# A change to a kernel

A Trainium2 kernel in Tile. Each change is traced through the code before it is run; then its result is given, and at the end why.

## The inputs

From the reference program:

~~~python
kernel_name = 'mk_recurrent_d2_jaxref_r4_5bc175'
~~~

The reference program's inputs, by name, type and shape:

~~~text
L0_attn_x: float32 [4, 1024, 256]
L0_attn_Wz: float32 [256, 256]
L0_attn_bz: float32 [256]
L0_attn_Wh: float32 [256, 256]
L0_attn_bh: float32 [256]
L0_ffn_gate_weight: float32 [16, 256]
L0_ffn_e_bias: float32 [16]
L0_ffn_gate_proj: float32 [16, 128, 256]
L0_ffn_up_proj: float32 [16, 128, 256]
L0_ffn_down_proj: float32 [16, 256, 128]
L1_attn_theta: float32 [16, 16]
L1_attn_W_c: float32 [256, 256]
L1_attn_b_c: float32 [256]
L1_ffn_router_w: float32 [16, 256]
L1_ffn_correction_bias: float32 [16]
L1_ffn_gate_w: float32 [16, 256, 64]
L1_ffn_up_w: float32 [16, 256, 64]
L1_ffn_down_w: float32 [16, 64, 256]
L1_ffn_shared_gate_w: float32 [512, 256]
L1_ffn_shared_up_w: float32 [512, 256]
L1_ffn_shared_down_w: float32 [256, 512]
~~~

## The kernel

This version passes the check below. Parts that the changes do not touch are left out, as marked.

~~~python
from contextlib import ExitStack, contextmanager
import concourse.bass as bass
from concourse.bass_types import dram_disjoint_views
import concourse.tile as tile
from concourse import mybir
from concourse.masks import make_identity
from concourse._compat import with_exitstack
F32 = mybir.dt.float32
F16 = mybir.dt.float16
I32 = mybir.dt.int32
AF = mybir.ActivationFunctionType
ALU = mybir.AluOpType
AX = mybir.AxisListType
P = 128
B, S, D = 4, 1024, 256
NT = S // P
KC = D // P
# ... lines 18 to 30 stand in the diff
    return -(-most // QUAD) * QUAD
EPS = 1e-5
BIG = 1e30
TWO_PI_NORMED = (6.28125, 0.0019353071795864769)
TWO_PI_ANY = (6.28125, 0.00193500518798828125, 3.0199159819567e-07)
INV_2PI = 0.15915494309189535
MARK = P / 2 + 0.5
PIECE = 1.0
PAIR, ATTEND, SHARE, ROUTED = 0.81, 1.7, 2.6, 2.5
GATHER = 5.1
# ... lines 41 to 43 left out
def two_layer_kernel(
    ctx: ExitStack,
    tc: tile.TileContext,
    x: bass.AP,
    wzh: bass.AP,
    b_zh: bass.AP,
    r0w: bass.AP,
    r0b: bass.AP,
    w0: bass.AP,
    theta: bass.AP,
    wc: bass.AP,
    bc: bass.AP,
    r1w: bass.AP,
    r1b: bass.AP,
    w1: bass.AP,
    gus1w: bass.AP,
    ds1w: bass.AP,
    out: bass.AP,
):
    nc = tc.nc
    const = ctx.enter_context(tc.tile_pool(name="const", bufs=1))
    wpool = ctx.enter_context(tc.tile_pool(name="wpool", bufs=1))
    xpool = ctx.enter_context(tc.tile_pool(name="xpool", bufs=1))
    work = ctx.enter_context(tc.tile_pool(name="work", bufs=2))
    small = ctx.enter_context(tc.tile_pool(name="small", bufs=2))
    psum = ctx.enter_context(tc.tile_pool(name="psum", bufs=2, space=bass.MemoryType.PSUM))
    side = ["mm"]
    def bank(tag, bufs):
        tag = side[0] if tag == "side" else tag
        return psum.tile([P, 512], F32, tag=tag, name=tag, bufs=bufs)
# ... lines 74 to 83 stand in the diff
    nc.sync.dma_start(out=r0w_sb, in_=r0w)
    r0b_sb = const.tile([P, E], F32, tag="r0b", name="r0b_sb")
    nc.sync.dma_start(out=r0b_sb, in_=r0b.partition_broadcast(P))
    wzh_sb = const.tile([P, KC, 2 * D], F32, tag="wzh", name="wzh_sb")
    nc.sync.dma_start(out=wzh_sb, in_=wzh)
    bzh_sb = const.tile([P, 2 * KC], F32, tag="bzh", name="bzh_sb")
    nc.sync.dma_start(out=bzh_sb, in_=b_zh)
    th_sb = const.tile([P, KC], F32, tag="theta", name="th_sb")
    nc.sync.dma_start(out=th_sb, in_=theta)
    wc_sb = const.tile([P, KC, D], F32, tag="wc", name="wc_sb")
    nc.sync.dma_start(out=wc_sb, in_=wc)
    bc_sb = const.tile([P, D], F32, tag="bc", name="bc_sb")
    nc.sync.dma_start(out=bc_sb, in_=bc.partition_broadcast(P))
    r1w_sb = const.tile([P, KC, E], F32, tag="r1w", name="r1w_sb")
    nc.sync.dma_start(out=r1w_sb, in_=r1w)
    r1b_sb = const.tile([P, E], F32, tag="r1b", name="r1b_sb")
    nc.sync.dma_start(out=r1b_sb, in_=r1b.partition_broadcast(P))
    ident = const.tile([P, P], F32, tag="ident", name="ident")
    make_identity(nc, ident)
    runs = {}
    for n in (G, E):
        m = const.tile([P, 2 * NT, n], F32, tag=f"run{n}", name=f"run{n}")
# ... lines 106 to 108 left out
    ones = const.tile([P, P], F32, tag="ones", name="ones")
    nc.gpsimd.memset(ones, 1.0)
    before_ = const.tile([P, P], F32, tag="before", name="before_")
    nc.gpsimd.memset(before_, 1.0)
    nc.gpsimd.affine_select(
        out=before_, in_=before_, compare_op=ALU.is_gt, fill=0.0, base=0, pattern=[[1, P]], channel_multiplier=-1
    )
# ... lines 116 to 121 stand in the diff
    nc.vector.tensor_scalar(hb_sb, bzh_sb, 0.5, None, ALU.mult)
    b21_sb = const.tile([P, 2 * KC], F32, tag="b21", name="b21_sb")
    nc.vector.tensor_scalar(b21_sb, bzh_sb, 2.0, 1.0, ALU.mult, ALU.add)
    half = const.tile([P, 1], F32, tag="half", name="half")
    nc.gpsimd.memset(half, 0.5)
    def cos_reduced(dst, src, tmp, parts):
        nc.vector.tensor_scalar(tmp, src, INV_2PI, MAGIC, ALU.mult, ALU.add)
# ... lines 129 to 131 left out
        at = src
        for part in parts:
            nc.vector.scalar_tensor_tensor(dst, tmp, -part, at, ALU.mult, ALU.add)
            at = dst
            yield
        nc.vector.scalar_tensor_tensor(dst, dst, -1.0, dst, ALU.mult, ALU.max)
    cth_tmp = const.tile([P, KC], F32, tag="cth_tmp", name="cth_tmp")
    cth = const.tile([P, KC], F32, tag="cth", name="cth")
# ... lines 140 to 190 stand in the diff
        flat = "p t n -> p (t n)"
        gt = small.tile(shape, F32, tag=f"gt{n}", name=f"gt{n}", bufs=1)
        nc.vector.tensor_tensor(gt, v, least.to_broadcast(shape), ALU.is_gt)
        eq = small.tile(shape, F32, tag=f"eq{n}", name=f"eq{n}", bufs=1)
        nc.vector.tensor_tensor(eq, v, least.to_broadcast(shape), ALU.is_equal)
# ... lines 196 to 198 left out
        nc.vector.tensor_reduce(above, gt, AX.X, ALU.add)
        place = small.tile(shape, F32, tag=f"place{n}", name=f"place{n}", bufs=1)
# ... lines 201 to 205 left out
        nc.vector.tensor_tensor(place, place, above.to_broadcast(shape), ALU.add)
        nc.vector.scalar_tensor_tensor(
            eq.rearrange(flat), place.rearrange(flat), float(quota), eq.rearrange(flat), ALU.is_le, ALU.mult
# ... lines 209 to 211 left out
    def two_of_four(v, tag):
        m = v.shape[1] // 4
# ... lines 214 to 229 left out
    def route(xnTs, rw, rb, masked_low, tag):
        nt = len(xnTs) * NT
        shape = [P, nt, E]
        flat = "p t e -> p (t e)"
        lg = bank(tag, 2)
        for i, xnT in enumerate(xnTs):
# ... lines 236 to 257 left out
        _, least = two_of_four(gs.rearrange(gflat), "g")
# ... lines 259 to 274 left out
        top = small.tile([P, nt, 8], F32, tag="top", name="top", bufs=1)
# ... lines 276 to 290 left out
    def places(em, g, unit, step, tag):
        nt = em.shape[1]
        nu = slot_tiles(nt * P, unit) * P // unit
        shape = [P, nt, E]
# ... lines 295 to 323 left out
        base = small.tile([P, E, 1], F32, tag="base", name="base", bufs=1)
# ... lines 325 to 329 left out
        nc.vector.tensor_tensor(upto, upto, base.to_broadcast([P, E, nt]), ALU.add)
        pos = small.tile(shape, F32, tag=f"eq{E}", name="pos", bufs=1)
# ... lines 332 to 337 left out
        top = small.tile([P, nt, 8], F32, tag="slot", name="slot", bufs=1)
        for c in range(nt):
            nc.vector.max(top[:, c, :], pos[:, c, :])
            if c % NT == NT - 1:
                yield PIECE
        mark = top[:, :, 0:TOPK]
        yield PIECE
        rest = small.tile([P, nt, TOPK], F32, tag="ptile", name="ptile", bufs=1)
        nc.vector.tensor_scalar(rest, mark, 1.0 / P, MAGIC, ALU.mult, ALU.add)
        nc.vector.tensor_scalar(rest, rest, MAGIC, 1.0 - QUAD * P, ALU.subtract, ALU.mult)
        nc.vector.scalar_tensor_tensor(rest, mark, float(QUAD), rest, ALU.mult, ALU.add)
        quad = small.tile([P, nt, TOPK], F32, tag="pin", name="pin", bufs=1)
        nc.vector.tensor_scalar(quad, mark, 1.0 / (QUAD * P), 0.5 / QUAD - 0.75, ALU.mult, ALU.add)
        nc.vector.tensor_scalar(quad, quad, MAGIC, None, ALU.add)
        nc.vector.tensor_scalar(quad, quad, MAGIC, float(QUAD * P - QUAD), ALU.subtract, ALU.mult)
        row = small.tile([P, nt, TOPK], I32, tag=f"row{g}", name="row", bufs=1)
        nc.vector.scalar_tensor_tensor(row, quad, QUAD * P - 1.0 - QUAD * MARK, rest, ALU.add, ALU.add)
# ... lines 355 to 361 stand in the diff
                count0[0:1, t : t + n].unsqueeze(2).to_broadcast([1, n, E]),
                ALU.is_le,
            )
            nc.vector.tensor_reduce(expert[:, t : t + n, :], done, AX.X, ALU.add)
        of_unit = small.tile([1, nu], I32, tag=f"of_unit{g}", name="of_unit", bufs=1)
        nc.vector.tensor_scalar(of_unit, expert[:, :, 0], float(E - 1), float(step), ALU.min, ALU.mult)
        return row, top, of_unit
    def weights_by_slot(comb, top, pos, g):
        nt = comb.shape[1]
        w = small.tile([P, nt, TOPK], F32, tag=f"wk{g}", name="wk", bufs=1)
        for i in range(0, nt, NS):
# ... lines 373 to 379 stand in the diff
                top[:, ts, 0:TOPK].unsqueeze(3).to_broadcast(shape),
                ALU.is_equal,
            )
            yield PIECE
            nc.vector.tensor_tensor(hit, hit, comb[:, ts, :].unsqueeze(2).to_broadcast(shape), ALU.mult)
            nc.vector.tensor_reduce(w[:, ts, :].unsqueeze(3), hit, AX.X, ALU.add)
        return w
    def twice_silu(dst, t, v):
        nc.scalar.activation(t, v, AF.Tanh, scale=0.5)
        nc.vector.scalar_tensor_tensor(dst, t, 1.0, v, ALU.add, ALU.mult)
    def offset(table, engine, u, cache, most):
        if u not in cache:
            n = min(8, table.shape[1] - u)
            _, values = nc.values_load_multi_w_load_instructions(
# ... lines 394 to 397 left out
                skip_runtime_bounds_check_because="the kernel holds it to the last expert's",
            )
            for i, v in enumerate(values):
                cache[u + i] = v
# ... lines 402 to 409 stand in the diff
    def gru(xnT, b, tags=("mm", "mm")):
        hT = work.tile([P, KC, S], F32, tag="big_a", name="hT", bufs=1)
        for q in range(NQ):
            cols = slice(q * TB, (q + 1) * TB)
            for c in range(KC):
                pk, pp = bank(tags[0], 2), bank(tags[1], 2)
                for ps, c0 in ((pk, c * P), (pp, D + c * P)):
                    for kc in range(KC):
                        nc.tensor.matmul(
                            ps,
                            lhsT=wzh_sb[:, kc, c0 : c0 + P],
                            rhs=xnT[:, kc, cols],
# ... lines 422 to 425 left out
                co = work.tile([P, TB], F32, tag="sg", name="co", bufs=4)
                tg = work.tile([P, TB], F32, tag="act", name="tg", bufs=4)
                v1 = work.tile([P, TB], F32, tag="sg", name="v1", bufs=4)
                nc.scalar.activation(co, pk, AF.Tanh, bias=hb_sb[:, c : c + 1], scale=0.5)
                nc.scalar.activation(tg, pp, AF.Tanh, bias=hb_sb[:, KC + c : KC + c + 1], scale=0.5)
                yield PIECE
                nc.scalar.activation(v1, pp, AF.Identity, bias=b21_sb[:, KC + c : KC + c + 1], scale=2.0)
                nc.scalar.activation(co, co, AF.Identity, bias=half, scale=-0.5)
# ... lines 434 to 437 left out
                before = -1.0 if q == 0 else hT[:, c, q * TB - 1 : q * TB]
                nc.vector.tensor_tensor_scan(hT[:, c, cols], co, tg, before, ALU.mult, ALU.add)
                yield PIECE
            hr = work.tile([P, NS, D], F32, tag="o", name="hr", bufs=OB)
            for s0 in range(0, NS, 2):
                tp = bank(tags[s0 // 2 % 2], 2)
                for s in (s0, s0 + 1):
                    t = q * NS + s
                    for kc in range(KC):
                        at = (s - s0) * D + kc * P
                        nc.tensor.transpose(tp[:, at : at + P], hT[:, kc, t * P : (t + 1) * P], ident)
# ... lines 449 to 465 stand in the diff
        offsets, loaded, made = {}, {}, {}
        expert = lambda t: offset(of_tile, mybir.EngineType.PE, t, offsets, (E - 1) * WE)
        def turn(j):
            if j % per == 0:
                xs = work.tile([P, QUAD, D], F32, tag="q", name="xs", bufs=QB)
                nc.sync.dma_start(out=xs, in_=by_quads(rows_in[g])[j // per])
                loaded[j // per] = xs
            xs = loaded[j // per]
            tp = bank("tp", 2)
            for i in range(2):
                for kc in range(KC):
                    at = (i * KC + kc) * P
                    nc.tensor.transpose(
                        tp[:, at : at + P], xs[:, j % per * 2 + i, kc * P : (kc + 1) * P], ident
                    )
            xT = work.tile([P, 2, KC, P], F32, tag="act", name="xT", bufs=4)
            nc.scalar.copy(xT.rearrange("p i k t -> p (i k t)"), tp)
            return xT
        def hidden(j, xT):
            ps = bank("gu", 2)
# ... lines 486 to 501 left out
        def turn_hidden(h):
            tp = bank("tp", 2)
# ... lines 504 to 508 left out
        def down(j, hT):
            ps = bank("acc", 2)
# ... lines 511 to 518 left out
            if j % per == 0:
                made[j // per] = work.tile([P, QUAD, D], F32, tag="o", name="o", bufs=OB)
# ... lines 521 to 529 left out
        for j in range(-2, n + 1):
# ... lines 531 to 533 left out
            if 0 <= j + 1 < n:
                h[j + 1] = hidden(j + 1, xT.pop(j + 1))
            yield
            if 0 <= j < n:
                hT[j] = turn_hidden(h.pop(j))
            yield
            if 0 <= j - 1:
                down(j - 1, hT.pop(j - 1))
            yield
    def gathered(r, g, row, c):
        for k in range(TOPK):
            nc.gpsimd.indirect_dma_start(
                out=r[:, k, :],
                out_offset=None,
                in_=rows_out[g],
                in_offset=bass.IndirectOffsetOnAxis(ap=row[:, c, k : k + 1], axis=0),
            )
    def silu_twice_rows(y):
        for s in range(0, NS, 2):
            t = work.tile([P, 2, D], F32, tag="t", name="t", bufs=1)
# ... lines 554 to 560 stand in the diff
                late.pop()()
            last = yield from ahead.pop(0)()
            if last:
                late.append(last)
        for first, second in pieces:
            first()
# ... lines 567 to 573 stand in the diff
        if late:
            late.pop()()
    def gated0(g, i, b, row, w):
        def piece(q, s):
            c = i * NT + q * NS + s
            at = {}
            def first():
                if s == 0:
# ... lines 582 to 588 stand in the diff
            def second():
                xs, hr, y = half0[q]
                r = at["r"]
                nc.scalar.activation(y[:, s, :], r[:, 0, :], AF.Identity, scale=w[:, c, 0:1])
                for k in range(1, TOPK):
                    nc.vector.scalar_tensor_tensor(
                        y[:, s, :], r[:, k, :], w[:, c, k : k + 1], y[:, s, :], ALU.mult, ALU.add
                    )
                yield PIECE
                if s == NS - 1:
                    yield from silu_twice_rows(y)
# ... lines 600 to 605 stand in the diff
            return first, second
        half0 = {}
        yield from lagged(piece(q, s) for q in range(NQ) for s in range(NS))
# ... lines 609 to 615 stand in the diff
        return xnTs, row, (yield from weights_by_slot(normalized(comb), top, em, g)), of_tile
# ... lines 617 to 623 stand in the diff
                next(steps)
        except StopIteration as end:
            return end.value
    def together(*steps):
        while not all(other.done for other in steps):
            clock[0] += PIECE
            for other in steps:
                other.advance(clock[0])
# ... lines 632 to 638 left out
    class Beside:
        def __init__(self, steps, pace=1.0):
            self.steps, self.due, self.done, self.pace = steps, None, False, pace
        def advance(self, now):
            if self.due is None:
                self.due = now
            while not self.done and self.due <= now:
                pause = next(self.steps, None)
                if pause is None:
                    self.done = True
                else:
                    self.due = max(self.due, now - PIECE) + pause * self.pace
        def finish(self):
            self.done = True
            return all_of(self.steps)
    clock = [0.0]
    def run(steps, us, beside=(), until=None):
        for i, _ in enumerate(steps, 1):
            clock[0] += us
            for other in beside:
                with behind():
                    other.advance(clock[0])
            if i == until:
                break
    normed = nc.dram_tensor("normed", (B, S, D), F32).ap()
    normedT = nc.dram_tensor("normedT", (B, P, KC * S), F32).ap()
    attended = nc.dram_tensor("attended", (B, S, D), F32).ap()
# ... lines 666 to 686 stand in the diff
            yield PIECE
        xnT = work.tile([P, KC, S], F32, tag="xnT", name="xnT", bufs=3)
        nc.sync.dma_start(out=xnT.rearrange("p k s -> p (k s)"), in_=normedT[b])
# ... lines 690 to 696 stand in the diff
            nc.scalar.activation(projT[:, kc, :], projT[:, kc, :], AF.Sin, bias=half_pi, scale=-1.0)
        yield PIECE
# ... lines 699 to 705 stand in the diff
                for kc in range(KC):
                    nc.tensor.matmul(
                        ps[:, i * D : (i + 1) * D],
                        lhsT=projT[:, kc, (c + i) * P : (c + i + 1) * P],
                        rhs=wc_sb[:, kc, :],
# ... lines 711 to 717 stand in the diff
        _, projT, val = ready[b]
        den = small.tile([P, NT, NQ], F32, tag="den", name="den")
        blocks = []
        for q in range(NQ):
            cols = slice(q * TB, (q + 1) * TB)
            av = [bank("acc", 2) for _ in range(NS // 2)]
            def score(t):
                ps = bank("mm", 2)
                for kc in range(KC):
                    nc.tensor.matmul(
                        ps,
# ... lines 729 to 733 left out
                es = work.tile([P, TB], F32, tag="act", name="es", bufs=4)
                nc.scalar.activation(es, ps, AF.Exp, scale=0.25, accum_out=den[:, t, q : q + 1])
# ... lines 736 to 747 left out
            for t in range(NT):
# ... lines 749 to 755 left out
            sv = work.tile([P, NS, D], F32, tag="o", name="sv", bufs=OB)
            for s in range(0, NS, 2):
# ... lines 758 to 760 left out
                else:
                    nc.scalar.copy(to, av[s // 2])
            blocks.append(sv)
            yield
        rden = small.tile([P, NT], F32, tag="rden", name="rden")
        nc.vector.tensor_tensor(rden, den[:, :, 0], den[:, :, 1], ALU.add)
        nc.vector.reciprocal(rden, rden)
        for q in range(NQ):
            for s in range(NS):
                sv = blocks[q][:, s, :]
                c = q * NS + s
                nc.vector.scalar_tensor_tensor(sv, sv, rden[:, c : c + 1], bc_sb, ALU.mult, ALU.add)
            nc.sync.dma_start(out=halves(attended, b)[:, q * NS : (q + 1) * NS, :], in_=blocks[q])
    NSH = 512 // P
    def share(b):
        xnT = ready[b][0]
        for q in range(NQ):
            xr = xnT[:, :, q * TB : (q + 1) * TB]
            ys = [bank("acc", 2) for _ in range(NS // 2)]
            def hidden(j):
                g, u = bank("mm", 2), bank("gu", 2)
                for ps, w in ((g, s1_sb[:, 0]), (u, s1_sb[:, 1])):
                    for kc in range(KC):
                        nc.tensor.matmul(
                            ps,
# ... lines 786 to 790 left out
                sg = work.tile([P, TB], F32, tag="sg", name="sg", bufs=4)
                h = work.tile([P, TB], F32, tag="act", name="act", bufs=4)
# ... lines 793 to 811 left out
                last = (j, h)
                yield
            down(*last)
            o = work.tile([P, NS, D], F32, tag="o", name="ysh", bufs=OB)
            for s in range(0, NS, 2):
                nc.scalar.mul(o[:, s : s + 2, :].rearrange("p s d -> p (s d)"), ys[s // 2], 0.5)
            nc.scalar.dma_start(out=halves(shared, b)[:, q * NS : (q + 1) * NS, :], in_=o)
# ... lines 819 to 832 stand in the diff
                for kc in range(KC):
                    for i in range(2):
                        at = (kc * 2 + i) * P
                        nc.tensor.transpose(tp[:, at : at + P], xs[:, 2 * u + i, kc * P : (kc + 1) * P], ident)
                to = xT[:, :, u * 2 * P : (u + 1) * 2 * P]
                of = tp.rearrange("p (k t) -> p k t", k=KC)
                if u:
# ... lines 840 to 845 stand in the diff
            for u in range(2):
                cols = slice(u * 2 * P, (u + 1) * 2 * P)
                for kc in range(KC):
                    nc.tensor.matmul(
                        ps[:, cols],
                        lhsT=we[:, u, kc * P : (kc + 1) * P],
# ... lines 852 to 855 left out
            t = work.tile([P, QUAD * P], F32, tag="sg", name="t1", bufs=4)
            h = work.tile([P, QUAD * P], F32, tag="act", name="h1", bufs=4)
            twice_silu(h[I1:P, :], t[0:I1, :], ps[0:I1, :])
            nc.vector.tensor_tensor(h[I1:P, :], h[I1:P, :], ps[I1:P, :], ALU.mult)
            return h, we
        def down(j, h, we):
            o = work.tile([P, QUAD, D], F32, tag="o", name="o1", bufs=OB)
            for u in range(2):
                ps = bank("acc", 2)
                for i in range(2):
                    at = (2 * u + i) * P
                    nc.tensor.matmul(
                        ps[:, i * D : (i + 1) * D],
                        lhsT=h[I1:P, at : at + P],
                        rhs=we[I1:P, u, KC * P :],
                        start=True,
                        stop=True,
                    )
                to = o[:, 2 * u : 2 * u + 2, :].rearrange("p i d -> p (i d)")
                if u:
# ... lines 876 to 882 stand in the diff
                xT[j + 1] = fetch(j + 1)
            if 0 <= j < nq:
                h[j] = hidden(*xT.pop(j))
            yield
            if 0 <= j - 1:
# ... lines 888 to 902 stand in the diff
                for k in range(TOPK):
                    nc.vector.scalar_tensor_tensor(
                        y[:, s, :], r[:, k, :], w[:, c, k : k + 1], y[:, s, :], ALU.mult, ALU.add
                    )
                yield PIECE
                if s == NS - 1:
                    xs = load_half(x1, b, q, "g", GB)
                    yield from silu_twice_rows(y)
                    nc.vector.scalar_tensor_tensor(y, y, 0.5, av, ALU.mult, ALU.mult)
                    yield PIECE
                    nc.vector.tensor_tensor(xs, xs, y, ALU.add)
# ... lines 914 to 922 stand in the diff
        hs[b] = [load_half(x, b, q, *(("r", RB) if (b, q) in ((1, 0), (2, 0), (2, 1)) else ())) for q in range(NQ)]
    routed = [all_of(prep0(0, hs))]
    all_of(gru(routed[0][0][0], 0, ("gu", "acc")))
    for i in range(4):
# ... lines 927 to 936 stand in the diff
        yield from gru(routed[2][0][0], 3)
    def combine0(g):
        while g not in stored:
# ... lines 940 to 956 stand in the diff
    ready, routed1 = {}, []
    starting = Beside(start_last())
# ... lines 959 to 980 stand in the diff
        run(attend(b), ATTEND, [combined, routing, last_routing] if b else [combined, routing])
        if b == 0:
            together(routing)
        preparing = Beside(prep1(b + 1, "side"))
        run(share(b), SHARE, [combined, last_routing, preparing])
        together(preparing)
    together(combined, last_routing)
    run(attend(2), ATTEND)
    rest = share(2)
    run(rest, SHARE, until=2 * NSH + 1)
    run(experts1(routed1[2]), ROUTED)
    gating = Beside(then(*(gated1(b) for b in range(B))), 0.8)
    preparing = Beside(prep1(3, "side"))
    run(rest, SHARE, [gating, preparing])
    together(preparing)
    run(attend(3), ATTEND, [gating])
    run(share(3), SHARE, [gating])
    together(gating)
def _rows(a):
    return a.reshape(-1, P, *a.shape[1:]).swapaxes(0, 1)
def _laid_out(i, np):
# ... lines 1002 to 1004 left out
    return {
# ... lines 1006 to 1010 left out
        "w0": np.concatenate(
# ... lines 1012 to 1019 left out
            axis=1,
# ... lines 1021 to 1035 left out
def kernel(**inputs):
# ... lines 1037 to 1041 left out
    for name, a in _laid_out({k: np.asarray(v) for k, v in inputs.items()}, np).items():
        a = np.ascontiguousarray(a)
        arrays[f"in_{name}_dram"] = a
        args.append(
            nc.dram_tensor(f"in_{name}_dram", a.shape, mybir.dt.from_np(a.dtype), kind="ExternalInput").ap()
        )
    args.append(nc.dram_tensor("out_dram", (B, S, D), F32, kind="ExternalOutput").ap())
# ... lines 1049 to 1052 left out
~~~

## The check

Each version is built for the chip and then run in the instruction-level simulator with its race detector on. The run must end, and the outputs must be finite and agree with the reference within bounds. A version can fail by a data race, a semaphore race, a deadlock, NaN or inf, wrong values, a read of memory that it has not written, or a refusal by the build. The simulator fills memory that was never written with NaN and refuses most reads of bytes that still belong to an earlier tile. Tile gives a tile its slot at its first write; tiles of one tag take their slots in the order in which the code first writes them, while other ready work may be reordered; a deadlock over slots is found when the kernel is built.

## Change 1, to the kernel above

~~~diff
--- before.py
+++ after.py
@@ -18,13 +18,14 @@
 TB = 512
 NQ = S // TB
 NS = TB // P
-XB, GB, RB, QB, OB = 5, 3, 3, 3, 3
+XB, GB, RB, QB, OB = 5, 4, 3, 3, 3
 E, G = 16, 4
 TOPK = 4
 GROUPS0 = ((0,), (1, 2), (3,))
 QUAD = 4
 UNIT1 = 2 * P
 I1 = 64
+INFO = 5
 WE = 3 * D
 def slot_tiles(n, unit):
     most = (n * TOPK // unit + E - 1) * unit // P
@@ -74,10 +75,11 @@
     def halves(dram, b):
         return dram[b].rearrange("(c p) d -> p c d", p=P)
     def load_half(dram, b, q, tag="x", bufs=XB):
-        pool = work if tag in "ry" else xpool
-        t = pool.tile([P, NS, D], F32, tag=tag, name=f"{tag}_half", bufs=bufs)
-        nc.sync.dma_start(out=t, in_=halves(dram, b)[:, q * NS : (q + 1) * NS, :])
-        return t
+        pool = work if tag == "r" else xpool
+        width = D + INFO if tag == "x" else D
+        t = pool.tile([P, NS, width], F32, tag=tag, name=f"{tag}_half", bufs=bufs)
+        nc.sync.dma_start(out=t[:, :, 0:D], in_=halves(dram, b)[:, q * NS : (q + 1) * NS, :])
+        return t[:, :, 0:D]
     x1 = nc.dram_tensor("x1", (B, S, D), F32).ap()
     hs = {b: [load_half(x, b, q) for q in range(NQ)] for b in GROUPS0[0]}
     r0w_sb = const.tile([P, KC, E], F32, tag="r0w", name="r0w_sb")
@@ -116,6 +118,13 @@
     NU = max(slot_tiles(B * S, UNIT1) * P // UNIT1, *(slot_tiles(len(g) * S, P) for g in GROUPS0))
     count0 = const.tile([P, NU], F32, tag="count0", name="count0")
     nc.gpsimd.iota(count0, [[1, NU]], base=0, channel_multiplier=0, allow_small_or_imprecise_dtypes=True)
+    own = const.tile([P, QUAD], F32, tag="own", name="own")
+    nc.gpsimd.iota(own, [[P, QUAD]], base=0, channel_multiplier=1, allow_small_or_imprecise_dtypes=True)
+    nc.vector.tensor_scalar(own, own, MARK, None, ALU.add)
+    result0 = const.tile([P, B * NT], F32, tag="result0", name="result0")
+    nc.gpsimd.iota(
+        result0, [[P * TOPK, B * NT]], base=0, channel_multiplier=TOPK, allow_small_or_imprecise_dtypes=True
+    )
     half_pi = const.tile([P, 1], F32, tag="half_pi", name="half_pi")
     nc.gpsimd.memset(half_pi, HALF_PI)
     hb_sb = const.tile([P, 2 * KC], F32, tag="hb", name="hb_sb")
@@ -140,51 +149,45 @@
     for _ in cos_reduced(cth, th_sb, cth_tmp, TWO_PI_ANY):
         pass
     nc.scalar.activation(cth, cth, AF.Sin, bias=half_pi, scale=-1.0)
-    def norms(halves_):
-        n = len(halves_) * NS
-        mv = small.tile([P, n, 2], F32, tag="mv", name="mv", bufs=1)
-        for i, t in enumerate(halves_):
-            stats = small.tile([P, NS, 6], F32, tag="stats", name="stats")
-            for c in range(NS):
-                nc.vector.bn_stats(stats[:, c, :], t[:, c, :])
-                nc.vector.bn_aggr(mv[:, i * NS + c, :], stats[:, c, :])
-                if c % 2:
-                    yield PIECE
-        va = small.tile([P, n], F32, tag="va", name="va", bufs=1)
+    def norm_transposed(q, src, dst, xnT, tag):
+        mv = small.tile([P, NS, 2], F32, tag="mv", name="mv")
+        stats = small.tile([P, NS, 6], F32, tag="stats", name="stats")
+        for c in range(NS):
+            nc.vector.bn_stats(stats[:, c, :], src[:, c, :])
+            nc.vector.bn_aggr(mv[:, c, :], stats[:, c, :])
+            if c % 2:
+                yield PIECE
+        va = small.tile([P, NS], F32, tag="va", name="va")
         nc.vector.tensor_scalar(va, mv[:, :, 1], EPS, None, ALU.add)
-        y = small.tile([P, n], F32, tag="rstd", name="rstd")
-        nc.scalar.activation(y, va, AF.Sqrt)
-        yield PIECE
-        nc.vector.reciprocal(y, y)
-        t = small.tile([P, n], F32, tag="newton", name="newton", bufs=1)
-        nc.vector.tensor_tensor(t, y, y, ALU.mult)
-        nc.vector.tensor_tensor(t, t, va, ALU.mult)
-        nc.vector.tensor_scalar(t, t, -0.5, 1.5, ALU.mult, ALU.add)
-        nc.vector.tensor_tensor(y, y, t, ALU.mult)
-        shift = small.tile([P, n], F32, tag="shift", name="shift")
+        y = small.tile([P, NS], F32, tag="rstd", name="rstd")
+        bits = y.bitcast(I32)
+        nc.vector.tensor_scalar(bits, va.bitcast(I32), 1, None, ALU.arith_shift_right)
+        nc.vector.tensor_scalar(bits, bits, -1.0, float(0x5F3759DF), ALU.mult, ALU.add)
+        t = small.tile([P, NS], F32, tag="newton", name="newton", bufs=1)
+        for _ in range(3):
+            nc.vector.tensor_tensor(t, y, y, ALU.mult)
+            nc.vector.scalar_tensor_tensor(t, t, -0.5, va, ALU.mult, ALU.mult)
+            nc.vector.scalar_tensor_tensor(y, t, 1.5, y, ALU.add, ALU.mult)
+        shift = small.tile([P, NS], F32, tag="shift", name="shift")
         nc.vector.scalar_tensor_tensor(shift, mv[:, :, 0], -1.0, y, ALU.mult, ALU.mult)
-        return [(shift[:, i * NS : (i + 1) * NS], y[:, i * NS : (i + 1) * NS]) for i in range(len(halves_))]
-    def norm_transposed(halves_, stat, tag):
-        xnT = work.tile([P, KC, S], F32, tag="xnT", name="xnT", bufs=3)
-        for q in range(NQ):
-            xn = halves_[q]
-            shift, rstd = stat[q]
+        yield PIECE
+        for s in range(NS):
+            nc.scalar.activation(
+                dst[:, s, 0:D], src[:, s, :], AF.Identity, bias=shift[:, s : s + 1], scale=y[:, s : s + 1]
+            )
+            if s % 2:
+                yield PIECE
+        for kc in range(KC):
+            tp = bank(tag, 2)
             for s in range(NS):
-                nc.scalar.activation(
-                    xn[:, s, :], xn[:, s, :], AF.Identity, bias=shift[:, s : s + 1], scale=rstd[:, s : s + 1]
-                )
-                if s % 2:
-                    yield PIECE
-            for kc in range(KC):
-                tp = bank(tag, 2)
-                for s in range(NS):
-                    nc.tensor.transpose(tp[:, s * P : (s + 1) * P], xn[:, s, kc * P : (kc + 1) * P], ident)
-                if kc == 0:
-                    nc.vector.tensor_copy(xnT[:, kc, q * TB : (q + 1) * TB], tp)
-                else:
-                    nc.scalar.copy(xnT[:, kc, q * TB : (q + 1) * TB], tp)
-                yield PIECE
-        return xnT
+                nc.tensor.transpose(tp[:, s * P : (s + 1) * P], dst[:, s, kc * P : (kc + 1) * P], ident)
+            if kc == 0:
+                nc.vector.tensor_copy(xnT[:, kc, q * TB : (q + 1) * TB], tp)
+            else:
+                nc.scalar.copy(xnT[:, kc, q * TB : (q + 1) * TB], tp)
+            yield PIECE
+    def transposed_tile():
+        return work.tile([P, KC, S], F32, tag="xnT", name="xnT", bufs=3)
     def chosen(v, least, quota, n):
         nt = v.shape[1]
         shape = [P, nt, n]
@@ -355,7 +358,7 @@
         expert = small.tile([1, nu, 1], F32, tag="expert", name="expert", bufs=1)
         for t in range(0, nu, 16):
             n = min(16, nu - t)
-            done = small.tile([1, n, E], F32, tag="wide", name="done")
+            done = small.tile([1, n, E], F32, tag="wide", name="done", bufs=1)
             nc.vector.tensor_tensor(
                 done,
                 last[0:1, :].unsqueeze(1).to_broadcast([1, n, E]),
@@ -373,7 +376,7 @@
             ts = slice(i, i + NS)
             shape = [P, NS, TOPK, E]
             yield PIECE
-            hit = small.tile(shape, F32, tag="wide", name="hit")
+            hit = small.tile(shape, F32, tag="wide", name="hit", bufs=1)
             nc.vector.tensor_tensor(
                 hit,
                 pos[:, ts, :].unsqueeze(2).to_broadcast(shape),
@@ -402,8 +405,12 @@
         return cache[u]
     G1 = len(GROUPS0)
     NSLOT = [slot_tiles(len(s) * S, P) for s in GROUPS0] + [slot_tiles(B * S, UNIT1)]
-    rows_in = [nc.dram_tensor(f"rows_in{g}", (n * P, D), F32).ap() for g, n in enumerate(NSLOT)]
-    rows_out = [nc.dram_tensor(f"rows_out{g}", (n * P, D), F32).ap() for g, n in enumerate(NSLOT)]
+    rows_in = [
+        nc.dram_tensor(f"rows_in{g}", (n * P, D + INFO if g == G1 else D), F32).ap() for g, n in enumerate(NSLOT)
+    ]
+    rows_in[G1 - 1] = rows_in[0]
+    rows_out = [nc.dram_tensor(f"rows_out{g}", (n * P, D), F32).ap() for g, n in enumerate(NSLOT[:G1])]
+    results = nc.dram_tensor("results", (B * S * TOPK + QUAD * P, D), F32).ap()
     hidden_rows = nc.dram_tensor("hidden_rows", (B, S, D), F32).ap()
     def by_quads(rows):
         return rows.rearrange("(n p i) d -> n p i d", p=P, i=QUAD)
@@ -449,17 +456,20 @@
                 nc.scalar.copy(hr[:, s0 : s0 + 2, :].rearrange("p s d -> p (s d)"), tp)
                 yield PIECE
             nc.scalar.dma_start(out=halves(hidden_rows, b)[:, q * NS : (q + 1) * NS, :], in_=hr)
-    def dispatch(g, tokens, row):
-        n = len(tokens) * NS * TOPK
-        views = dram_disjoint_views(rows_in[g], n)
-        for i in range(n):
-            c, k = divmod(i, TOPK)
+    def scattered(views, tokens, row, c0):
+        for i, view in enumerate(views):
+            s, k = divmod(i, TOPK)
             nc.gpsimd.indirect_dma_start(
-                out=views[i],
-                out_offset=bass.IndirectOffsetOnAxis(ap=row[:, c, k : k + 1], axis=0),
-                in_=tokens[c // NS][:, c % NS, :],
+                out=view,
+                out_offset=bass.IndirectOffsetOnAxis(ap=row[:, c0 + s, k : k + 1], axis=0),
+                in_=tokens[:, s, :],
                 in_offset=None,
             )
+    def dispatch(g, tokens, row):
+        n = NS * TOPK
+        views = dram_disjoint_views(rows_in[g], len(tokens) * n)
+        for i, t in enumerate(tokens):
+            scattered(views[i * n : (i + 1) * n], t, row, i * NS)
     def experts0(g, of_tile):
         ns = of_tile.shape[1]
         per = QUAD // 2
@@ -554,7 +564,7 @@
             twice_silu(y[:, s : s + 2, :], t, y[:, s : s + 2, :])
             yield PIECE
     LAG = RB - 1
-    def lagged(pieces):
+    def lagged(pieces, pause=GATHER):
         ahead, late = [], []
         def next_second():
             if late:
@@ -567,7 +577,7 @@
             ahead.append(second)
             if len(ahead) > LAG:
                 yield from next_second()
-            yield GATHER - 2 * PIECE
+            yield max(pause - 2 * PIECE, PIECE)
         while ahead:
             yield from next_second()
             yield PIECE
@@ -582,7 +592,7 @@
                     half0[q] = (
                         load_half(x, b, q, "g", GB),
                         load_half(hidden_rows, b, q, "g", GB),
-                        work.tile([P, NS, D], F32, tag="y", name="y", bufs=2),
+                        xpool.tile([P, NS, D + INFO], F32, tag="x", name="y", bufs=XB)[:, :, 0:D],
                     )
                 at["r"] = r = work.tile([P, TOPK, D], F32, tag="r", name="r", bufs=RB)
                 gathered(r, g, row, c)
@@ -600,6 +610,7 @@
                     nc.vector.scalar_tensor_tensor(y, y, -0.25, hr, ALU.mult, ALU.mult)
                     yield PIECE
                     nc.vector.tensor_tensor(xs, xs, y, ALU.add)
+                    x1_halves[b].append((xs, y))
                     return lambda: nc.sync.dma_start(
                         out=halves(x1, b)[:, q * NS : (q + 1) * NS, :], in_=xs
                     )
@@ -609,7 +620,9 @@
     def prep0(g, hs):
         xnTs = []
         for b in GROUPS0[g]:
-            xnTs.append((yield from norm_transposed(hs[b], (yield from norms(hs[b])), "mm")))
+            xnTs.append(transposed_tile())
+            for q in range(NQ):
+                yield from norm_transposed(q, hs[b][q], hs[b][q], xnTs[-1], "mm")
         em, comb = yield from route(xnTs, r0w_sb, r0b_sb, False, "mm")
         row, top, of_tile = yield from places(em, g, P, WE, "mm")
         dispatch(g, [t for b in GROUPS0[g] for t in hs[b]], row)
@@ -617,7 +630,8 @@
     def cleared(g, part, parts):
         n = NSLOT[g] // QUAD // parts
         a = by_quads(rows_in[g])[part * n : (part + 1) * n].rearrange("n p i d -> p n (i d)")
-        nc.sync.dma_start(out=a, in_=zeros.unsqueeze(1).to_broadcast(a.shape))
+        zs = zeros.rearrange("p i d -> p (i d)")[:, 0 : a.shape[2]]
+        nc.sync.dma_start(out=a, in_=zs.unsqueeze(1).to_broadcast(a.shape))
     def all_of(steps):
         try:
             while True:
@@ -666,21 +680,31 @@
     shared = nc.dram_tensor("shared", (B, S, D), F32).ap()
     em1 = small.tile([P, B * NT, E], F32, tag="em1", name="em1", bufs=1)
     comb1 = small.tile([P, B * NT, E], F32, tag="comb1", name="comb1", bufs=1)
+    x1_halves = {b: [] for b in range(B)}
     def route1(b, tag):
-        hs = [load_half(x1, b, q) for q in range(NQ)]
-        yield 3.0
-        xnT = yield from norm_transposed(hs, (yield from norms(hs)), tag)
+        xnT = transposed_tile()
         for q in range(NQ):
-            nc.sync.dma_start(out=halves(normed, b)[:, q * NS : (q + 1) * NS, :], in_=hs[q])
+            while len(x1_halves[b]) <= q:
+                yield PIECE
+            src, dst = x1_halves[b][q]
+            yield from norm_transposed(q, src, dst, xnT, tag)
+            nc.sync.dma_start(out=halves(normed, b)[:, q * NS : (q + 1) * NS, :], in_=dst)
         nc.sync.dma_start(out=normedT[b], in_=xnT.rearrange("p k s -> p (k s)"))
         em, comb = yield from route([xnT], r1w_sb, r1b_sb, True, tag)
         ts = slice(b * NT, (b + 1) * NT)
         nc.vector.tensor_copy(em1[:, ts, :], em)
         nc.vector.tensor_copy(comb1[:, ts, :], normalized(comb))
     def dispatch1():
-        halves1 = [load_half(normed, b, q) for b in range(B) for q in range(NQ)]
         row, top, of_unit = yield from places(em1, G1, UNIT1, 1, "tp")
-        dispatch(G1, halves1, row)
+        n = B * NQ * NS * TOPK
+        views = dram_disjoint_views(rows_in[G1], n)
+        for i in range(B * NQ):
+            t = xpool.tile([P, NS, D + INFO], F32, tag="x", name="t_half", bufs=XB)
+            ts = slice(i * NS, (i + 1) * NS)
+            nc.sync.dma_start(out=t[:, :, 0:D], in_=halves(normed, i // NQ)[:, i % NQ * NS : (i % NQ + 1) * NS, :])
+            nc.vector.tensor_copy(t[:, :, D : D + TOPK], top[:, ts, 0:TOPK])
+            nc.vector.tensor_copy(t[:, :, D + TOPK : D + INFO], result0[:, ts].unsqueeze(2).to_broadcast([P, NS, INFO - TOPK]))
+            scattered(views[i * NS * TOPK : (i + 1) * NS * TOPK], t, row, i * NS)
         routed1.extend((row, (yield from weights_by_slot(comb1, top, em1, G1)), of_unit))
     def prep1(b, tag):
         while b not in routed_done:
@@ -690,7 +714,7 @@
         yield PIECE
         projT = work.tile([P, KC, S], F32, tag="big_a", name="projT", bufs=1)
         for kc in range(KC):
-            k = work.tile([P, S], F32, tag="y", name="k", bufs=2)
+            k = work.tile([P, S], F32, tag="y", name="k", bufs=1)
             for _ in cos_reduced(projT[:, kc, :], xnT[:, kc, :], k, TWO_PI_NORMED):
                 yield PIECE
         for kc in range(KC):
@@ -699,7 +723,10 @@
         for kc in range(KC):
             nc.vector.tensor_scalar(projT[:, kc, :], projT[:, kc, :], cth[:, kc : kc + 1], None, ALU.mult)
         yield PIECE
-        val = [xpool.tile([P, NS, D], F32, tag="x", name="val", bufs=XB) for _ in range(NQ)]
+        if b == 0:
+            val = [xpool.tile([P, NS, D + INFO], F32, tag="x", name="val", bufs=XB)[:, :, 0:D] for _ in range(NQ)]
+        else:
+            val = [val1[:, q] for q in range(NQ)]
         for c in range(0, NT, 2):
             ps = bank(tag, 2)
             for i in range(2):
@@ -711,7 +738,7 @@
                         start=(kc == 0),
                         stop=(kc == KC - 1),
                     )
-            nc.scalar.copy(val[c // NS][:, c % NS : c % NS + 2, :].rearrange("p c d -> p (c d)"), ps)
+            nc.scalar.copy(val[c // NS][:, c % NS : c % NS + 2, :], ps.rearrange("p (c d) -> p c d", d=D))
             yield PIECE
         ready[b] = xnT, projT, val
     def attend(b):
@@ -819,14 +846,28 @@
             yield
     def experts1(of_unit):
         nq = NSLOT[G1] // QUAD
-        offsets, made = {}, {}
+        offsets, dests = {}, {}
+        views = dram_disjoint_views(results, NSLOT[G1])
         def fetch(j):
-            xs = w1_sb[:, 9 + j % 3, :].rearrange("p (i d) -> p i d", d=D)
+            xs = xs1[:, j % 3]
             nc.sync.dma_start(out=xs, in_=by_quads(rows_in[G1])[j])
-            we = w1_sb[:, 6 + j % 3, :].rearrange("p (u n) -> p u n", u=2)
+            we = we1[:, j % 3]
             for u in range(2):
                 e = offset(of_unit, mybir.EngineType.SP, 2 * j + u, offsets, E - 1)
                 nc.sync.dma_start(out=we[:, u, :], in_=w1[bass.ds(e, 1)].rearrange("a p n -> p (a n)"))
+            rank = small.tile([P, QUAD, TOPK], F32, tag="rank", name="rank", bufs=1)
+            nc.vector.scalar_tensor_tensor(
+                rank,
+                xs[:, :, D : D + TOPK],
+                -float(QUAD * P * j),
+                own.unsqueeze(2).to_broadcast([P, QUAD, TOPK]),
+                ALU.add,
+                ALU.is_gt,
+            )
+            to_row = small.tile([P, QUAD, 1], F32, tag="to_row", name="to_row", bufs=1)
+            nc.vector.tensor_reduce(to_row, rank, AX.X, ALU.add)
+            dest = small.tile([P, QUAD], I32, tag="dest", name="dest", bufs=3)
+            nc.vector.tensor_tensor(dest, to_row[:, :, 0], xs[:, :, D + TOPK], ALU.add)
             xT = work.tile([P, KC, QUAD * P], F32, tag="q", name="xT1", bufs=QB)
             for u in range(2):
                 tp = bank("tp", 2)
@@ -840,6 +881,7 @@
                     nc.scalar.copy(to, of)
                 else:
                     nc.vector.tensor_copy(to, of)
+            dests[j] = dest
             return xT, we
         def hidden(xT, we):
             ps = bank("gu", 2)
@@ -876,7 +918,14 @@
                     nc.scalar.copy(to, ps)
                 else:
                     nc.vector.tensor_copy(to, ps)
-            nc.scalar.dma_start(out=by_quads(rows_out[G1])[j], in_=o)
+            dest = dests.pop(j)
+            for i in range(QUAD):
+                nc.gpsimd.indirect_dma_start(
+                    out=views[QUAD * j + i],
+                    out_offset=bass.IndirectOffsetOnAxis(ap=dest[:, i : i + 1], axis=0),
+                    in_=o[:, i, :],
+                    in_offset=None,
+                )
         xT, h = {}, {}
         for j in range(-1, nq + 1):
             if j + 1 < nq:
@@ -888,15 +937,16 @@
                 down(j - 1, *h.pop(j - 1))
             yield
     def gated1(b):
-        row, w, _ = routed1
+        _, w, _ = routed1
+        chosen_results = results[0 : B * S * TOPK].rearrange("(c p k) d -> c p k d", p=P, k=TOPK)
         def piece(q, s):
             c = b * NT + q * NS + s
             at = {}
             def first():
                 if s == 0:
-                    half1[q] = load_half(shared, b, q, "y", 2), load_half(attended, b, q, "g", GB)
+                    half1[q] = load_half(shared, b, q), load_half(attended, b, q, "g", GB)
                 at["r"] = r = work.tile([P, TOPK, D], F32, tag="r", name="r", bufs=RB)
-                gathered(r, G1, row, c)
+                nc.sync.dma_start(out=r, in_=chosen_results[c])
             def second():
                 y, av = half1[q]
                 r = at["r"]
@@ -914,9 +964,16 @@
                     nc.sync.dma_start(out=halves(out, b)[:, q * NS : (q + 1) * NS, :], in_=xs)
             return first, second
         half1 = {}
-        yield from lagged(piece(q, s) for q in range(NQ) for s in range(NS))
-    zeros = work.tile([P, QUAD * D], F32, tag="y", name="zeros", bufs=2)
+        yield from lagged((piece(q, s) for q in range(NQ) for s in range(NS)), 2.0)
+    zeros = work.tile([P, QUAD, D + INFO], F32, tag="y", name="zeros", bufs=1)
     nc.gpsimd.memset(zeros, 0.0)
+    nc.gpsimd.iota(
+        zeros[:, :, D + TOPK],
+        [[P, QUAD]],
+        base=B * S * TOPK,
+        channel_multiplier=1,
+        allow_small_or_imprecise_dtypes=True,
+    )
     w0_sb = wpool.tile([P, E * WE], F32, tag="w", name="w0_sb")
     cleared(0, 0, 1)
     for b in (1, 2, 3):
@@ -927,10 +984,9 @@
         cols = slice(i * 4 * WE, (i + 1) * 4 * WE)
         nc.sync.dma_start(out=w0_sb[:, cols], in_=w0[:, cols])
     cleared(1, 0, 1)
-    cleared(2, 0, 1)
     routed.append(all_of(prep0(1, hs)))
     all_of(gru(routed[1][0][0], 1, ("gu", "acc")))
-    stored, x1_done, routed_done = set(), set(), set()
+    stored, routed_done = set(), set()
     def start_last():
         routed.append((yield from prep0(2, hs)))
         yield from gru(routed[1][0][1], 2)
@@ -940,17 +996,14 @@
             yield PIECE
         for i, b in enumerate(GROUPS0[g]):
             yield from gated0(g, i, b, routed[g][1], routed[g][2])
-            x1_done.add(b)
     def routes1(bs, tag):
         for b in bs:
-            while b not in x1_done:
-                yield PIECE
             yield from route1(b, tag)
             routed_done.add(b)
     def clears(g, parts):
         for i in range(parts):
             cleared(g, i, parts)
-            yield 6.0
+            yield 9.0
     def then(*steps):
         for g in steps:
             yield from g
@@ -959,22 +1012,24 @@
     run(experts0(0, routed[0][3]), PAIR, [starting])
     stored.add(0)
     together(starting)
-    clearing = Beside(clears(G1, 10))
+    clearing = Beside(clears(G1, 20))
     combined = Beside(then(*(combine0(g) for g in range(len(GROUPS0)))))
     routing = Beside(then(routes1((0, 1, 2), "side")))
     preparing = Beside(prep1(0, "side"))
     run(experts0(1, routed[1][3]), PAIR, [clearing, combined, routing])
     stored.add(1)
-    together(clearing)
-    run(experts0(2, routed[2][3]), PAIR, [combined, routing, preparing])
+    run(experts0(2, routed[2][3]), PAIR, [clearing, combined, routing, preparing])
     stored.add(2)
     side[0] = "tp"
-    together(preparing)
-    w1_sb = wpool.tile([P, 12, KC * 512], F32, tag="w", name="w1_sb")
-    s1_sb = w1_sb[:, 0:3, :].rearrange("p w (k n) -> p w k n", k=KC)
+    together(preparing, clearing)
+    w1_sb = wpool.tile([P, E * WE], F32, tag="w", name="w1_sb")
+    s1_sb = w1_sb[:, 0 : 6 * 512].rearrange("p (w k n) -> p w k n", w=3, k=KC)
     nc.sync.dma_start(out=s1_sb[:, 0:2], in_=gus1w)
     ds1_sb = s1_sb[:, 2].rearrange("p k (a d) -> p (k a) d", d=D)
     nc.sync.dma_start(out=ds1_sb, in_=ds1w)
+    val1 = w1_sb[:, 3072 : 3072 + NT * D].rearrange("p (q s d) -> p q s d", q=NQ, d=D)
+    we1 = w1_sb[:, 5120 : 5120 + 3 * 2 * 512].rearrange("p (b u n) -> p b u n", b=3, u=2)
+    xs1 = w1_sb[:, 8192 : 8192 + 3 * QUAD * (D + INFO)].rearrange("p (b i d) -> p b i d", b=3, i=QUAD)
     combined.pace = routing.pace = 0.7
     last_routing = Beside(then(routes1((3,), "side"), dispatch1()), 0.5)
     for b in range(2):
~~~

### Trace

1. The diff in order.
 - `GB` goes from 3 to 4 and `INFO = 5` is new. Tag `x` tiles widen to D+5 = 261 floats.
 - Constants `own` and `result0` are new.
 - Norms become `norm_transposed(q, src, dst, xnT, tag)`, with an integer-seeded reciprocal square root.
 - Tag `wide` drops to 1 buffer.
 - `rows_in` gains 5 columns for G1, and `rows_in[G1 - 1] = rows_in[0]`. `rows_out[G1]` gives way to `results`.
 - `dispatch` is split into `scattered`. `lagged` takes a pause. In `gated0`, `y` moves to tag `x`. `cleared` slices `zeros`.
 - `route1` takes its inputs from `x1_halves`. `dispatch1` appends marks and a result base.
 - `k` and `zeros` share tag `y` with one buffer. `val` moves into `w1_sb` for b>0.
 - `experts1` computes `dest` and scatters into `results`; `gated1` reads those plainly.
 - `cleared(2,0,1)` is gone and the G1 clears become 20 parts.

2. `GB`, widths and space. `x` grows 5·4·5·4 = 400 B, `g` grows 4096 B, `y` goes from 2·4096 to 4176 (down 4016), and `wide` loses 1024 B. The rest is a few hundred bytes, so growth is near zero.

3. `w1_sb` is now E·WE = 16·768 = 12288 floats. `s1` covers 0..3071, `val1` 3072..5119, `we1` 5120..8191, and `xs1` 8192..8192+3·4·261−1 = 11323. These are disjoint and inside the tile.

4. Does the new reciprocal square root work? The seed is 0x5F3759DF − (bits>>1). The Trainium skill ("DVE: scalar operands, raw-bit mode…") keeps shifts raw and exact, and arithmetic goes through fp32, which rounds only low seed bits. Then t = y², t = −0.5·t·va and y = (t+1.5)·y, three times. That is Newton's step, and it converges.

5. Do marks and rows agree? Take slot tile t = 4q+i, partition p, mark m = 128t+p+64.5.
 - m/128 rounds to t+1, so rest = 4m − 511(t+1).
 - quad = round(m/512 − 0.625) = q, times 508.
 - row = 508q + 511 − 258 + rest = 512q + 4p + i.
 - `by_quads` "(n p i)" puts that row at xs[p, i] of quad q. `own` = 128i+p+64.5 equals m − 512q exactly.
 - `rank` counts marks above its own, which is k in the descending `top`. `result0` = 512c+4p, and adding k gives row (c p k). `gated1` reads "(c p k)", so the mapping holds.

6. Padding of G1. Marks are 0, so rank is 0 and dest = 16384 + 128i + p, at most 16895. `results` has 16384+512 rows, so this is in bounds. Pads of different quads repeat the same rows through views declared disjoint. Nothing reads those rows. Whether the detector looks at actual rows is not printed, so this stays a small risk.

7. `cleared` for 1024-wide tensors slices flat `zeros` 0..1023. Columns 260, 521 and 782 carry about 16384 rather than 0. These go only to pad rows of groups 0 and 1, whose results no `row` selects, and they are finite.
 Clears of G1: NSLOT = 160 tiles, 40 quads, 2 per part over 20 parts. Complete.

8. Can slots of `x`, `g`, `y` cycle? `y` of `gated0` and its `xs` are freed by `route1` of the same half, which needs `xnT`, not later `x` or `g` tiles. `val` for b=0 holds 2 of 5 until `attend(0)`, leaving 3 to rotate. `k` may queue behind `zeros`, whose remaining readers are clears that need nothing from `k`. No cycle appears. `dest` with 3 buffers is live for j−1, j and j+1: enough.

9. `rows_in[G1 - 1] = rows_in[0]`: G1 = 3, so group 2 (batch 3) shares DRAM with group 0 (batch 0). Both have 48 slot tiles. Unfilled rows keep group 0's finite rows, so the missing clear is harmless. But does group 2's dispatch come after group 0's last read in program order?

10. The readers are in `run(experts0(0, routed[0][3]), PAIR, [starting])`. `turn(j)` does `nc.sync.dma_start(out=xs, in_=by_quads(rows_in[g])[j // per])` on every even j. With 48 tiles and per = 2 there are 24 turns and 12 quad loads. The loop runs j from −2 to 24 with at least three yields a trip. Turns run two ahead, so the load for turn 22 stands at trip index 22, after at least 66 yields, clock 66·0.81 = 53.5 or later. Turn 12, a middle one, stands at 36·0.81 = 29 or later.

11. The writer is in `starting`, whose body begins `routed.append((yield from prep0(2, hs)))`, ahead of both `gru` calls. `prep0` does two `norm_transposed` of 2+1+2+2 = 7 pauses, 14 units. Then come `route` and `places` (for nt = 8, two pauses of `places` are printed), then `dispatch(g, …)`. Pauses are 1.0 and the pace is 1.0. The middles of `route` and `places` are left out; reaching 53 would need nearly 40 pauses in those two. The visible density is one pause for several operations, which puts the dispatch near clock 25 to 45, before the last loads of group 0.

12. Is there a line that holds it back? `stored.add(0)` gates only `combine0`. `together(starting)` follows the run but only finishes what is left. `prep0(2)` waits on nothing. Tile orders by traced order: quads already traced are read before the scatter, and quads traced later are read after it.
 Those later quads therefore hold batch 3's rows. Experts of group 0 compute on them, `rows_out[0]` is stored, and batch 0's gather adds the wrong tokens. The separate `rows_in2` previously kept this apart. The values are finite and ordered, so neither a race nor NaN comes of it.

13. Weighing: the mark arithmetic, the layout in `w1_sb`, the slots and the padding rows hold. The alias in `rows_in` meets a dispatch traced beside the reader, and no printed line delays it. The exact pause count is hidden, which leaves some doubt. The forecast is finite but wrong values in batch 0.

Verdict before the run: it gives wrong values (chance of passing: 36 in 100).

### Result

The version failed with a data race.

~~~text
RaceCondition: Single-core race (core 0)
WRITE(results) without proper synchronization with prior op WRITE(results) that updates DMASW3_49 to 1056, but this WRITE only waited on DMASW3_49 >= 1040. Both are SDMA packets (numbered per (queue, engine) ring, over the whole run, in the order their producers registered them): prior is packet #523 on SWDGE queue 0 (qPoolDynamic) engine 12; current is packet #527 on SWDGE queue 0 (qPoolDynamic) engine 12: same ring (engine 12), but no packet from #523 up to (not including) #527 carries DMB or WB, and a bit on the later packet itself orders nothing before it. Remedy: DMB or WB on the earlier  [cut]
Prior Instruction I-9575 :  PL DMACopy wait:S[DMASW3_49]>=1040 out=[dt.float32@results_set:[[256, 16896], [1, 256]]] in=[dt.float32@o1_9555_set+768:[[1024, 128], [1, 256]], dt.int32@dest_9407_set+3:[[4, 128], [1, 1]], R[Pool_last_index_9573]] queue=qPoolDynamic mode=Copy oob_is_err=True cce_op=AluOpType.bypass single_packet=False ant_dge_precooked=False  update:S[DMASW3_49]+=16
Current Instruction I-9628 :  PL DMACopy wait:S[DMASW7_49]>=1040 out=[dt.float32@results_set:[[256, 16896], [1, 256]]] in=[dt.float32@o1_9608_set+768:[[1024, 128], [1, 256]], dt.int32@dest_9460_set+3:[[4, 128], [1, 1]], R[Pool_last_index_9626]] queue=qPoolDynamic mode=Copy oob_is_err=True cce_op=AluOpType.bypass single_packet=False ant_dge_precooked=False  update:S[DMASW7_49]+=16
~~~

## Trying a fix

Step 6 holds the fault: both `results` writes use `dest` column 3, and pads of adjacent quads name the same rows; packets #523 and #527 share engine 12's ring unordered. Each quad needs its own pad rows. Step 12's separate overwrite through `rows_in[0]` is held back as well. The message is cut.

~~~diff
--- before.py
+++ after.py
@@ -411,5 +411,5 @@
     rows_in[G1 - 1] = rows_in[0]
     rows_out = [nc.dram_tensor(f"rows_out{g}", (n * P, D), F32).ap() for g, n in enumerate(NSLOT[:G1])]
-    results = nc.dram_tensor("results", (B * S * TOPK + QUAD * P, D), F32).ap()
+    results = nc.dram_tensor("results", (B * S * TOPK + NSLOT[G1] * P, D), F32).ap()
     hidden_rows = nc.dram_tensor("hidden_rows", (B, S, D), F32).ap()
     def by_quads(rows):
@@ -626,4 +626,6 @@
         em, comb = yield from route(xnTs, r0w_sb, r0b_sb, False, "mm")
         row, top, of_tile = yield from places(em, g, P, WE, "mm")
+        while g == G1 - 1 and 0 not in stored:
+            yield PIECE
         dispatch(g, [t for b in GROUPS0[g] for t in hs[b]], row)
         return xnTs, row, (yield from weights_by_slot(normalized(comb), top, em, g)), of_tile
@@ -867,4 +869,8 @@
             to_row = small.tile([P, QUAD, 1], F32, tag="to_row", name="to_row", bufs=1)
             nc.vector.tensor_reduce(to_row, rank, AX.X, ALU.add)
+            nc.vector.tensor_scalar(
+                rank[:, :, 0], xs[:, :, D + TOPK], B * S * TOPK - 0.5, float(QUAD * P * j), ALU.is_gt, ALU.mult
+            )
+            nc.vector.tensor_tensor(to_row[:, :, 0], to_row[:, :, 0], rank[:, :, 0], ALU.add)
             dest = small.tile([P, QUAD], I32, tag="dest", name="dest", bufs=3)
             nc.vector.tensor_tensor(dest, to_row[:, :, 0], xs[:, :, D + TOPK], ALU.add)
~~~

Real bases end at 16380, so only pads gain 512j. The last pad row is 16384 + 512·39 + 511 = 36863, inside 36864 rows, and fp32 holds it exactly. `rank` is reused, so SBUF does not grow. Group 2's dispatch now follows every load of group 0, and `stored.add(0)` precedes `together(starting)`, so the wait ends. The remaining risk is a hidden ordering fault in the later phases, which the race left untested. Chance of passing: 71 in 100.

The patched version produced NaN or inf.

~~~text
NonfiniteError: shared has 131072 nan elements, 100%
~~~

### A second try, on top of the first

The race is gone; the first patch cured it, and a fault it hid now shows. The message counts 131072 elements, NS·P·D = 4·128·256: one half of one batch in `shared`, all NaN. That is the size `load_half(shared, b, q)` reads. The simulator fills memory that was never written with NaN, so an early read is likelier than a NaN computed by `share`. Change 1 passes 2.0 to `lagged` in `gated1`, so the pause after a piece falls from 3.1 to 1.0, times pace 0.8. `gating` runs beside `rest`, `attend(3)` and `share(3)`, and only pace kept its batch 3 behind `share(3)`. Likely, as some yields are left out, it now traces the load before the store. A repair must make `gated1(b)` wait for both stores; retuning the pause would leave this to counts.

~~~diff
--- before.py
+++ after.py
@@ -684,4 +684,5 @@
     comb1 = small.tile([P, B * NT, E], F32, tag="comb1", name="comb1", bufs=1)
     x1_halves = {b: [] for b in range(B)}
+    shared_halves = set()
     def route1(b, tag):
         xnT = transposed_tile()
@@ -846,4 +847,5 @@
                 nc.scalar.mul(o[:, s : s + 2, :].rearrange("p s d -> p (s d)"), ys[s // 2], 0.5)
             nc.scalar.dma_start(out=halves(shared, b)[:, q * NS : (q + 1) * NS, :], in_=o)
+            shared_halves.add((b, q))
             yield
     def experts1(of_unit):
@@ -971,4 +973,6 @@
             return first, second
         half1 = {}
+        while (b, NQ - 1) not in shared_halves:
+            yield PIECE
         yield from lagged((piece(q, s) for q in range(NQ) for s in range(NS)), 2.0)
     zeros = work.tile([P, QUAD, D + INFO], F32, tag="y", name="zeros", bufs=1)
~~~

Each `gated1(b)` now traces its first load after the second store of `share(b)`, and `attend(b)` is exhausted before `share(b)`, so `attended` is covered too. `together(gating)` comes after `run(share(3), ...)`, so the wait ends; no tile is held meanwhile and no space is added. The doubt is whether the NaN came from the load at all, and whether wrong values lie behind it. Chance of passing: 80 in 100.

The patched version passed the check.

The run confirms the pad rows and the waits together; it was not made on a chip. The race went with the first patch, the NaN with the second. Both waits add more order than needed: `gated1(b)` gives up overlap of its first half with `share(b)`'s second, and group 2's dispatch waits for `stored.add(0)`. The "separate overwrite" is unproven; it and the order behind the NaN rest on guesses at left-out yields.

## Why change 1 failed

A shared ring does not order two writes; the message says so, and so does the Trainium skill ("DMA: Bandwidth & Descriptors"). Views declared disjoint therefore need distinct rows across quads, padding included, unless some other wait orders the two writes. Before the change each quad stored plainly to its own rows of `rows_out[G1]`, so no two could meet. On a chip the overlap would be harmless: `gated1` reads only `results[0 : B * S * TOPK]`.

The second fault has another rule. Tile orders a load behind a store only if the store is traced first. A load of `shared` traced before `share(b)` stores that half reads memory that was never written, which the simulator fills with NaN. No wait was written for that order; the longer pause, `GATHER - 2 * PIECE`, likely kept the loads late enough. With `shared_halves` the order no longer depends on pauses.

The trace in hindsight. Step 6 had the cause of the race: "Pads of different quads repeat the same rows through views declared disjoint." It then put the matter aside because nothing reads those rows. That settles the values, but a write-write race needs no reader. It left open whether the checker compares actual rows, although `dram_disjoint_views` removes precisely the waits that would have made the repeat legal. The trace also never set the shorter pause of 2.0 in `gated1` against the stores of `share`, which the second run brought out as NaN.

Steps 10 to 13 preferred the alias `rows_in[G1 - 1] = rows_in[0]`. Step 11 placed the dispatch at "clock 25 to 45" by a guessed density of pauses, and step 12 turned that guess into an overwrite. The alias line still stands in the patched version, but behind a wait, and no run shows wrong values. Step 13 then counted the padding rows among the things that hold, which the race refutes. The ranking put an estimate above a collision that the printed arithmetic proves wherever two quads have padding at the same place.

To carry over. When scatters are declared disjoint by `dram_disjoint_views`, compute the destination of the padding rows too, across iterations: unless another wait orders the two writes, a repeated row is an unordered write-write pair for the checker even if nobody reads it. When a change shortens a pause, check that each load is still traced after its store.
